# A change to a kernel

A Trainium2 kernel in Tile for eight cores. Each change is traced through the code before it is run; then its result is given, and at the end why.

## The inputs

From the reference program:

~~~python
kernel_name = 'mk_adj_resnorm_d1_adj_r2_1f7e69'
_drawn_inputs = setup_float32
def setup_float32(seed: int=0):
    np.random.seed(seed)
    _w = jnp.asarray
    def _rec_inputs():
        import jax
        import jax.numpy as jnp
        _gk = jax.random.key(0)
        x = -0.0001071 + 1.001 * jax.random.normal(jax.random.fold_in(_gk, 1), (8, 1500, 64), jnp.float32)
        _w = (1.0 + jnp.arange(1500, dtype=jnp.float32)) ** (-0.5)
        _w = _w / _w.mean()
        _pij = jnp.clip(0.0106667 * _w[:, None] * _w[None, :], 0.0, 1.0)
        _a = jax.random.uniform(jax.random.fold_in(_gk, 2), (8, 1500, 1500)) < _pij
        _af = _a.astype(jnp.float32)
        adj = _af
        return (x, adj)
    x, adj = _rec_inputs()
    def _L0_gnn_setup():
        import jax, jax.numpy as jnp
        import numpy as np
        B, N, F = (2, 1500, 64)
        H, OUT, ATT = (4, 16, 16)
        DENSITY = 0.01
        key = jax.random.key(0)
        ks = jax.random.split(key, 6)
        h = jax.random.normal(ks[0], (B, N, F), dtype=jnp.float32)
        a = (jax.random.uniform(ks[1], (B, N, N)) < DENSITY).astype(jnp.float32)
        glorot = lambda k, shape: jax.random.uniform(k, shape, jnp.float32, -1.0, 1.0) * jnp.sqrt(6.0 / (shape[-2] + shape[-1]))
        kernel = glorot(ks[2], (H, F, OUT))
        attention_kernel = glorot(ks[3], (H, F, ATT))
        attention_kernel_2 = glorot(ks[4], (H, F, ATT))
        bias = jax.random.normal(ks[5], (1, 1, H, OUT), dtype=jnp.float32) * 0.01
        return {'h': h, 'a': a, 'kernel': kernel, 'attention_kernel': attention_kernel, 'attention_kernel_2': attention_kernel_2, 'bias': bias}
    _L0_gnn_all = _L0_gnn_setup()
    _L0_gnn_in = {k: v for k, v in _L0_gnn_all.items() if k in ('kernel', 'attention_kernel', 'attention_kernel_2', 'bias')}
    del _L0_gnn_all
    return {'x': x, 'adj': adj, 'L0_gnn_kernel': _L0_gnn_in['kernel'], 'L0_gnn_attention_kernel': _L0_gnn_in['attention_kernel'], 'L0_gnn_attention_kernel_2': _L0_gnn_in['attention_kernel_2'], 'L0_gnn_bias': _L0_gnn_in['bias']}
def setup_float32(seed=0):
    import zlib
    import numpy as np
    out = dict(_drawn_inputs(seed))
    spreads = {}
    factors = {'L0_gnn_bias': 7.56}
    for name, (base, spread) in spreads.items():
        noise = np.random.default_rng([zlib.crc32(name.encode()), seed]).standard_normal(out[name].shape)
        drawn = base * np.exp(spread * noise) if base else spread * noise
        out[name] = jnp.asarray(drawn.astype(out[name].dtype))
    for name, factor in factors.items():
        out[name] = (out[name] * factor).astype(out[name].dtype)
    return out
def setup_inputs():
    return {k: jnp.asarray(v).astype(jnp.bfloat16) for k, v in setup_float32(0).items()}
~~~

## The kernel

This version passes the check below.

~~~python
import concourse.bass as bass
import concourse.tile as tile
from concourse import mybir
F32 = mybir.dt.float32
BF16 = mybir.dt.bfloat16
ACTF = mybir.ActivationFunctionType
OP = mybir.AluOpType
AX = mybir.AxisListType
N = 1500
NT = 12
CH = [(0, 512), (512, 512), (1024, 476)]
PSC = 2.0 ** -11
SHIFT = 25.6
def input_shard_spec():
    b = ("core_a", "core_b", "hbm")
    return {"x": (b, None, None), "adj": (b, None, None)}
def kernel(tc, ins, outs):
    nc = tc.nc
    x, adj = ins["x"], ins["adj"]
    kern, k1, k2, bias = (ins["L0_gnn_kernel"], ins["L0_gnn_attention_kernel"],
                          ins["L0_gnn_attention_kernel_2"], ins["L0_gnn_bias"])
    out = outs[0]
    ms = [min(128 * t, N - 128) for t in range(NT)]
    with (
        tc.sbuf_pool(name="const", bufs=1) as cp,
        tc.sbuf_pool(name="work", bufs=3) as wp,
        tc.sbuf_pool(name="fin", bufs=2) as fp,
        tc.psum_pool(name="zp", bufs=3) as zp,
        tc.psum_pool(name="ap", bufs=1) as ap_,
        tc.psum_pool(name="mp", bufs=1) as mp,
    ):
        xn = cp.tile([128, 3, 4, 64], BF16, name="xn")
        nc.vector.memset(xn[:, 2], 0.0)
        for c, (n0, w) in enumerate(CH):
            nc.scalar.dma_start(out=xn[0:w // 4, c], in_=x[0, n0:n0 + w, :].rearrange("(p j) f -> p j f", j=4))
        ws = cp.tile([65, 4, 32], BF16, name="ws")
        wo = cp.tile([65, 4, 32], BF16, name="wo")
        wf = cp.tile([65, 4, 32], BF16, name="wf")
        for t_, src, cval in ((ws, k1, -8704.0), (wo, k2, 1.0), (wf, kern, 1.0)):
            nc.gpsimd.memset(t_[:], 0.0)
            nc.scalar.dma_start(out=t_[0:64, :, 0:16], in_=src[:, :, :].rearrange("h f d -> f h d"))
            nc.gpsimd.memset(t_[64:65, :, 16:17], cval)
        bb = cp.tile([128, 64], BF16, name="bb")
        nc.scalar.dma_start(out=bb[:], in_=bias[0].rearrange("o h d -> o (h d)").to_broadcast((128, 64)) if False else bias[0, :, :, :].rearrange("o h d -> o (h d)").broadcast_to((128, 64)))
        at = cp.tile([128, NT, 1504], BF16, name="at")
        atx = cp.tile([128, NT, 16], BF16, name="atx")
        for (n0, n1) in ((0, 512), (512, 1024), (1024, 1488)):
            for b0, b1 in ((0, 4), (4, 8), (8, 11)):
                nc.sync.dma_start_transpose(out=at[:, b0:b1, n0:n1], in_=adj[0, n0:n1, 128 * b0:128 * b1])
            nc.sync.dma_start_transpose(out=at[:, 11:12, n0:n1], in_=adj[0, n0:n1, N - 128:N])
        nc.sync.dma_start_transpose(out=atx[:, 0:11, :], in_=adj[0, N - 16:N, 0:1408])
        nc.sync.dma_start_transpose(out=atx[:, 11:12, :], in_=adj[0, N - 16:N, N - 128:N])
        nc.gpsimd.tensor_copy(at[:, :, 1488:1500], atx[:, :, 4:16])
        idb = cp.tile([128, 128], BF16, name="idb")
        nc.gpsimd.memset(idb[:], 0.0)
        nc.gpsimd.affine_select(out=idb[:], in_=idb[:], compare_op=OP.not_equal, fill=1.0, base=0,
                                pattern=[[-1, 128]], channel_multiplier=1)
        idf = cp.tile([128, 128], F32, name="idf")
        nc.gpsimd.tensor_copy(idf[:], idb[:])
        nshift = cp.tile([128, 1], F32, name="nshift")
        nc.vector.memset(nshift[:], 0.2 / PSC)
        mhalf = cp.tile([128, 4], F32, name="mhalf")
        nc.vector.memset(mhalf[:], -0.5)
        xT = cp.tile([65, N], BF16, name="xT")
        nc.gpsimd.memset(xT[64:65, :], 1.0)
        fs1 = cp.tile([128, N], BF16, name="fs1")
        fs2 = cp.tile([128, N], BF16, name="fs2")
        fo = cp.tile([128, N], BF16, name="fo")
        ft = cp.tile([128, NT, 4, 32], BF16, name="ft")
        for c, (n0, w) in enumerate(CH):
            pt = mp.tile([64, 4, 128], BF16, name="pt", tag="m")
            for j in range(4):
                nc.tensor.transpose(pt[:, j, :], xn[:, c, j, :], idb[:])
            nc.vector.tensor_copy(xT[0:64, n0:n0 + w].rearrange("f (p j) -> f j p", j=4), pt[:, :, 0:w // 4])
        for c, (n0, w) in enumerate(CH):
            pp = zp.tile([128, 2, 512], F32, name="pp", tag="z")
            nc.tensor.matmul(pp[:, 0, 0:w], lhsT=ws[:].rearrange("f h d -> f (h d)"), rhs=xT[:, n0:n0 + w], start=True, stop=True)
            nc.tensor.matmul(pp[:, 1, 0:w], lhsT=wo[:].rearrange("f h d -> f (h d)"), rhs=xT[:, n0:n0 + w], start=True, stop=True)
            nc.scalar.mul(fs1[:, n0:n0 + w], pp[:, 0, 0:w], PSC)
            nc.vector.tensor_copy(fo[:, n0:n0 + w], pp[:, 1, 0:w])
            nc.scalar.mul(fs2[:, n0:n0 + w], pp[:, 0, 0:w], PSC * 0.25)
        for g in range(3):
            pf = zp.tile([128, 4, 4, 32], F32, name="pf", tag="z")
            for k in range(4):
                t = 4 * g + k
                nc.tensor.matmul(pf[:, k].rearrange("p h d -> p (h d)"), lhsT=xT[:, ms[t]:ms[t] + 128],
                                 rhs=wf[:].rearrange("f h d -> f (h d)"), start=True, stop=True)
            nc.vector.tensor_copy(ft[:, 4 * g:4 * g + 4], pf[:])
        nc.vector.memset(ft[0:36, 11], 0.0)
        res = cp.tile([128, 3, 4, 64], BF16, name="res")
        nc.vector.memset(res[:, 2], 0.0)
        u = 0
        for c, (n0, w) in enumerate(CH):
            agg = ap_.tile([128, 512], F32, name="agg", tag="agg")
            for t in range(NT):
                for p in range(2):
                    z = zp.tile([128, 2, 512], F32, name="z", tag="z")
                    for i in range(2):
                        h = 2 * p + i
                        nc.tensor.matmul(z[:, i, 0:w], lhsT=fo[32 * h:32 * h + 16, ms[t]:ms[t] + 128],
                                         rhs=fs1[32 * h:32 * h + 16, n0:n0 + w], start=True, stop=True)
                    wt = wp.tile([128, 2, 512], BF16, name="wt", tag="wt", bufs=4)
                    am = at[:, t:t + 1, n0:n0 + w].to_broadcast((128, 2, w)) if False else at[:, t:t + 1, n0:n0 + w].broadcast_to((128, 2, w))
                    onact = u % 8 == 7
                    if onact:
                        nc.scalar.activation(z[:, :, 0:w], z[:, :, 0:w], ACTF.Relu)
                    else:
                        nc.vector.scalar_tensor_tensor(z[:, :, 0:w], z[:, :, 0:w], 0.0, am, OP.max, OP.add)
                    for i in range(2):
                        h = 2 * p + i
                        nc.tensor.matmul(z[:, i, 0:w], lhsT=fo[32 * h:32 * h + 17, ms[t]:ms[t] + 128],
                                         rhs=fs2[32 * h:32 * h + 17, n0:n0 + w], start=False, stop=True,
                                         skip_group_check=True)
                    if onact:
                        w0 = wp.tile([128, 2, 512], BF16, name="w0", tag="w0", bufs=2)
                        nc.scalar.activation(w0[:, :, 0:w], z[:, :, 0:w], ACTF.Exp, scale=0.2 / PSC, bias=nshift[:])
                        nc.gpsimd.tensor_tensor(wt[:, :, 0:w], w0[:, :, 0:w], am, OP.mult)
                    else:
                        nc.scalar.activation(wt[:, :, 0:w], z[:, :, 0:w], ACTF.Exp, scale=0.2 / PSC)
                    for i in range(2):
                        h = 2 * p + i
                        nc.tensor.matmul(agg[32 * h:32 * h + 32, 0:w], lhsT=ft[:, t, h, :], rhs=wt[:, i, 0:w],
                                         start=(t == 0), stop=(t == NT - 1), skip_group_check=True)
                    u += 1
            np_ = w // 4
            asb = fp.tile([128, 512], F32, name="asb")
            nc.vector.tensor_copy(asb[:, 0:w], agg[:, 0:w])
            T = mp.tile([128, 4, 4, 32], F32, name="T", tag="m")
            for j in range(4):
                nc.tensor.transpose(T[0:np_, j].rearrange("p h d -> p (h d)"),
                                    asb[:, 0:w].rearrange("q (p j) -> q j p", j=4)[:, j, :], idf[:])
            rc = fp.tile([128, 4, 4, 1], F32, name="rc")
            nc.vector.tensor_scalar_max(rc[0:np_], T[0:np_, :, :, 16:17], 1e-30)
            nc.vector.reciprocal(rc[0:np_], rc[0:np_])
            y = fp.tile([128, 4, 64], F32, name="y")
            yv = y[:].rearrange("p j (h d) -> p j h d", h=4)
            nc.vector.tensor_tensor(yv[0:np_], T[0:np_, :, :, 0:16], rc[0:np_].broadcast_to((np_, 4, 4, 16)), OP.mult)
            bbv = bb[0:np_].rearrange("p (o d) -> p o d", o=1).broadcast_to((np_, 4, 64))
            nc.vector.tensor_tensor(y[0:np_], y[0:np_], bbv, OP.add)
            nc.vector.scalar_tensor_tensor(y[0:np_], y[0:np_], 0.0, xn[0:np_, c], OP.max, OP.add)
            st = fp.tile([128, 4], F32, name="st")
            nc.vector.reduce_sum(st[0:np_], y[0:np_], axis=AX.X)
            nc.vector.tensor_scalar_mul(st[0:np_], st[0:np_], 1.0 / 64)
            sv = lambda a: a[0:np_].rearrange("p (j o) -> p j o", o=1).broadcast_to((np_, 4, 64))
            nc.vector.tensor_tensor(y[0:np_], y[0:np_], sv(st), OP.subtract)
            sq = fp.tile([128, 4, 64], F32, name="sq")
            nc.vector.tensor_tensor(sq[0:np_], y[0:np_], y[0:np_], OP.mult)
            vr = fp.tile([128, 4], F32, name="vr")
            nc.vector.reduce_sum(vr[0:np_], sq[0:np_], axis=AX.X)
            nc.vector.tensor_scalar(vr[0:np_], vr[0:np_], 1.0 / 64, 1e-5, OP.mult, OP.add)
            rs = fp.tile([128, 4], F32, name="rs")
            nc.gpsimd.tensor_tensor(rs[0:np_], vr[0:np_], mhalf[0:np_], OP.pow)
            nc.vector.tensor_tensor(res[0:np_, c], y[0:np_], sv(rs), OP.mult)
        every = cp.tile([128, 8, 768], BF16, name="every")
        with tc.collective(replica_groups=[list(range(8))], shared_outs=[every[:]], sems=1) as cc:
            (recv,) = cc.sems
            inc = cc.remote_dma_broadcast_einops(every[:], res[:].rearrange("p c j d -> p (c j d)"), remote_sem=recv, repeat="R p f -> S p R f")
            cc.wait_inc(recv, inc, acquire=[every[:]])
        for c, (n0, w) in enumerate(CH):
            for b in range(8):
                eng = nc.sync if b % 2 else nc.scalar
                eng.dma_start(out=out[b, n0:n0 + w, :].rearrange("(p j) d -> p j d", j=4),
                              in_=every[0:w // 4, b, 256 * c:256 * c + 256].rearrange("p (j d) -> p j d", j=4))
~~~

## The check

Each version is built for the chip and then run in the instruction-level simulator with its race detector on. The run must end, and the outputs must be finite and agree with the reference within bounds. A version can fail by a data race, a semaphore race, a deadlock, NaN or inf, wrong values, a read of memory that it has not written, or a refusal by the build. The simulator fills memory that was never written with NaN and refuses most reads of bytes that still belong to an earlier tile. Tile gives a tile its slot at its first write; tiles of one tag take their slots in the order in which the code first writes them, while other ready work may be reordered; a deadlock over slots is found when the kernel is built.

## Change 1, to the kernel above

~~~diff
--- before.py
+++ after.py
@@ -6,158 +6,341 @@
 ACTF = mybir.ActivationFunctionType
 OP = mybir.AluOpType
 AX = mybir.AxisListType
+ET = mybir.EngineType
 N = 1500
 NT = 12
 CH = [(0, 512), (512, 512), (1024, 476)]
+MS = [min(128 * t, N - 128) for t in range(NT)]
 PSC = 2.0 ** -11
-SHIFT = 25.6
+ESC = 0.2 / PSC
 def input_shard_spec():
     b = ("core_a", "core_b", "hbm")
     return {"x": (b, None, None), "adj": (b, None, None)}
+def _units():
+    pats = {
+        0: [2, 2, "ft0", 2, 2, "fo1", 2, 2, "ft1", 2, 2, "fo2", 2, 2, "ft2", 2, 2, 2, "fs1", 2, 2, 2, "fs2",
+            2, 2, 2, 1, 2, 2, 2, 1, 2],
+        1: [2, 2, 1, 2, 2, 2, 1, 2, 2, 2, "T0", 2, 2, 2, 1, 2, 2, 2, 1, 2, 2, 2, 1, 2, 2, 2, 1, 2],
+        2: [2, 2, 1, 2, 2, 2, 1, 2, 2, 2, "T1", 2, 2, 2, 1, 2, 2, 2, 1, 2, 2, 2, 1, 2, 2, 2, 1, 2],
+    }
+    units = []
+    for c in range(3):
+        heads = [(t, h) for t in range(NT) for h in range(4)]
+        for it in pats[c]:
+            if isinstance(it, int):
+                take, heads = heads[:it], heads[it:]
+                if take:
+                    units.append(("H", c, take))
+            elif it[0] == "T":
+                units.append(("T", int(it[1])))
+            else:
+                units.append(("P", it[:2], int(it[2])))
+        while heads:
+            take, heads = heads[:2], heads[2:]
+            units.append(("H", c, take))
+    return units
 def kernel(tc, ins, outs):
     nc = tc.nc
     x, adj = ins["x"], ins["adj"]
     kern, k1, k2, bias = (ins["L0_gnn_kernel"], ins["L0_gnn_attention_kernel"],
                           ins["L0_gnn_attention_kernel_2"], ins["L0_gnn_bias"])
     out = outs[0]
-    ms = [min(128 * t, N - 128) for t in range(NT)]
     with (
         tc.sbuf_pool(name="const", bufs=1) as cp,
         tc.sbuf_pool(name="work", bufs=3) as wp,
         tc.sbuf_pool(name="fin", bufs=2) as fp,
-        tc.psum_pool(name="zp", bufs=3) as zp,
+        tc.psum_pool(name="z2", bufs=3) as z2p,
+        tc.psum_pool(name="z1", bufs=1) as z1p,
         tc.psum_pool(name="ap", bufs=1) as ap_,
-        tc.psum_pool(name="mp", bufs=1) as mp,
+        tc.manual_schedule(engines={ET.PE, ET.Activation, ET.DVE}),
     ):
         xn = cp.tile([128, 3, 4, 64], BF16, name="xn")
-        nc.vector.memset(xn[:, 2], 0.0)
-        for c, (n0, w) in enumerate(CH):
-            nc.scalar.dma_start(out=xn[0:w // 4, c], in_=x[0, n0:n0 + w, :].rearrange("(p j) f -> p j f", j=4))
         ws = cp.tile([65, 4, 32], BF16, name="ws")
         wo = cp.tile([65, 4, 32], BF16, name="wo")
         wf = cp.tile([65, 4, 32], BF16, name="wf")
-        for t_, src, cval in ((ws, k1, -8704.0), (wo, k2, 1.0), (wf, kern, 1.0)):
-            nc.gpsimd.memset(t_[:], 0.0)
-            nc.scalar.dma_start(out=t_[0:64, :, 0:16], in_=src[:, :, :].rearrange("h f d -> f h d"))
-            nc.gpsimd.memset(t_[64:65, :, 16:17], cval)
-        bb = cp.tile([128, 64], BF16, name="bb")
-        nc.scalar.dma_start(out=bb[:], in_=bias[0].rearrange("o h d -> o (h d)").to_broadcast((128, 64)) if False else bias[0, :, :, :].rearrange("o h d -> o (h d)").broadcast_to((128, 64)))
+        nc.vector.memset(ws[:], 0.0)
+        nc.vector.memset(wo[:], 0.0)
+        nc.vector.memset(wf[:], 0.0)
+        nc.vector.memset(xn[:, 2], 0.0)
+        def loadx(eng, c):
+            n0, w = CH[c]
+            eng.dma_start(out=xn[0:w // 4, c], in_=x[0, n0:n0 + w, :].rearrange("(p j) f -> p j f", j=4))
+        loadx(nc.sync, 0)
+        nc.scalar.dma_start(out=ws[0:64, :, 0:16], in_=k1[:, :, :].rearrange("h f d -> f h d"))
+        nc.sync.dma_start(out=wo[0:64, :, 0:16], in_=k2[:, :, :].rearrange("h f d -> f h d"))
+        loadx(nc.scalar, 1)
+        loadx(nc.sync, 2)
+        nc.scalar.dma_start(out=wf[0:64, :, 0:16], in_=kern[:, :, :].rearrange("h f d -> f h d"))
+        nc.scalar.dma_start(out=wf[64:65, :, 0:16], in_=bias[0, :, :, :])
         at = cp.tile([128, NT, 1504], BF16, name="at")
         atx = cp.tile([128, NT, 16], BF16, name="atx")
-        for (n0, n1) in ((0, 512), (512, 1024), (1024, 1488)):
-            for b0, b1 in ((0, 4), (4, 8), (8, 11)):
+        first = [(0, 1), (1, 4), (4, 8), (8, 11)]
+        rest = [(0, 4), (4, 8), (8, 11)]
+        for ci, (n0, n1) in enumerate(((0, 512), (512, 1024), (1024, 1488))):
+            for b0, b1 in (first if ci == 0 else rest):
                 nc.sync.dma_start_transpose(out=at[:, b0:b1, n0:n1], in_=adj[0, n0:n1, 128 * b0:128 * b1])
             nc.sync.dma_start_transpose(out=at[:, 11:12, n0:n1], in_=adj[0, n0:n1, N - 128:N])
         nc.sync.dma_start_transpose(out=atx[:, 0:11, :], in_=adj[0, N - 16:N, 0:1408])
         nc.sync.dma_start_transpose(out=atx[:, 11:12, :], in_=adj[0, N - 16:N, N - 128:N])
-        nc.gpsimd.tensor_copy(at[:, :, 1488:1500], atx[:, :, 4:16])
+        warm = cp.tile([128, 512], BF16, name="warm")
+        nc.vector.memset(warm[:], 0.0)
         idb = cp.tile([128, 128], BF16, name="idb")
         nc.gpsimd.memset(idb[:], 0.0)
         nc.gpsimd.affine_select(out=idb[:], in_=idb[:], compare_op=OP.not_equal, fill=1.0, base=0,
                                 pattern=[[-1, 128]], channel_multiplier=1)
-        idf = cp.tile([128, 128], F32, name="idf")
-        nc.gpsimd.tensor_copy(idf[:], idb[:])
-        nshift = cp.tile([128, 1], F32, name="nshift")
-        nc.vector.memset(nshift[:], 0.2 / PSC)
-        mhalf = cp.tile([128, 4], F32, name="mhalf")
-        nc.vector.memset(mhalf[:], -0.5)
-        xT = cp.tile([65, N], BF16, name="xT")
-        nc.gpsimd.memset(xT[64:65, :], 1.0)
-        fs1 = cp.tile([128, N], BF16, name="fs1")
-        fs2 = cp.tile([128, N], BF16, name="fs2")
-        fo = cp.tile([128, N], BF16, name="fo")
-        ft = cp.tile([128, NT, 4, 32], BF16, name="ft")
-        for c, (n0, w) in enumerate(CH):
-            pt = mp.tile([64, 4, 128], BF16, name="pt", tag="m")
-            for j in range(4):
-                nc.tensor.transpose(pt[:, j, :], xn[:, c, j, :], idb[:])
-            nc.vector.tensor_copy(xT[0:64, n0:n0 + w].rearrange("f (p j) -> f j p", j=4), pt[:, :, 0:w // 4])
-        for c, (n0, w) in enumerate(CH):
-            pp = zp.tile([128, 2, 512], F32, name="pp", tag="z")
-            nc.tensor.matmul(pp[:, 0, 0:w], lhsT=ws[:].rearrange("f h d -> f (h d)"), rhs=xT[:, n0:n0 + w], start=True, stop=True)
-            nc.tensor.matmul(pp[:, 1, 0:w], lhsT=wo[:].rearrange("f h d -> f (h d)"), rhs=xT[:, n0:n0 + w], start=True, stop=True)
-            nc.scalar.mul(fs1[:, n0:n0 + w], pp[:, 0, 0:w], PSC)
-            nc.vector.tensor_copy(fo[:, n0:n0 + w], pp[:, 1, 0:w])
-            nc.scalar.mul(fs2[:, n0:n0 + w], pp[:, 0, 0:w], PSC * 0.25)
-        for g in range(3):
-            pf = zp.tile([128, 4, 4, 32], F32, name="pf", tag="z")
-            for k in range(4):
-                t = 4 * g + k
-                nc.tensor.matmul(pf[:, k].rearrange("p h d -> p (h d)"), lhsT=xT[:, ms[t]:ms[t] + 128],
-                                 rhs=wf[:].rearrange("f h d -> f (h d)"), start=True, stop=True)
-            nc.vector.tensor_copy(ft[:, 4 * g:4 * g + 4], pf[:])
-        nc.vector.memset(ft[0:36, 11], 0.0)
-        res = cp.tile([128, 3, 4, 64], BF16, name="res")
-        nc.vector.memset(res[:, 2], 0.0)
-        u = 0
-        for c, (n0, w) in enumerate(CH):
-            agg = ap_.tile([128, 512], F32, name="agg", tag="agg")
-            for t in range(NT):
-                for p in range(2):
-                    z = zp.tile([128, 2, 512], F32, name="z", tag="z")
-                    for i in range(2):
-                        h = 2 * p + i
-                        nc.tensor.matmul(z[:, i, 0:w], lhsT=fo[32 * h:32 * h + 16, ms[t]:ms[t] + 128],
-                                         rhs=fs1[32 * h:32 * h + 16, n0:n0 + w], start=True, stop=True)
-                    wt = wp.tile([128, 2, 512], BF16, name="wt", tag="wt", bufs=4)
-                    am = at[:, t:t + 1, n0:n0 + w].to_broadcast((128, 2, w)) if False else at[:, t:t + 1, n0:n0 + w].broadcast_to((128, 2, w))
-                    onact = u % 8 == 7
-                    if onact:
-                        nc.scalar.activation(z[:, :, 0:w], z[:, :, 0:w], ACTF.Relu)
+        cc4 = cp.tile([128, 4], F32, name="cc4")
+        nc.gpsimd.memset(cc4[:], 0.0)
+        nc.gpsimd.affine_select(out=cc4[:], in_=cc4[:], compare_op=OP.not_equal, fill=-1.0625, base=-16,
+                                pattern=[[-32, 4]], channel_multiplier=1)
+        nc.gpsimd.tensor_copy(at[:, :, 1488:1500], atx[:, :, 4:16])
+        ccol = cp.tile([128, 1], F32, name="ccol")
+        nc.vector.reduce_sum(ccol[:], cc4[:], axis=AX.X)
+        eshift = cp.tile([128, 1], F32, name="eshift")
+        nc.vector.memset(eshift[:], ESC)
+        epsc = cp.tile([128, 1], F32, name="epsc")
+        nc.vector.memset(epsc[:], 1e-5)
+        nc.vector.memset(wo[64:65, :, 16:17], 1.0)
+        nc.vector.memset(wf[64:65, :, 16:17], 1.0)
+        xT = [cp.tile([65, 512], BF16, name=f"xT{c}") for c in range(3)]
+        for c in range(3):
+            nc.vector.memset(xT[c][64:65, :], 1.0)
+        tb = cp.tile([65, 128], BF16, name="tb")
+        fs1 = [cp.tile([128, 512], BF16, name=f"fs1{c}") for c in range(3)]
+        fs2 = [cp.tile([128, 512], BF16, name=f"fs2{c}") for c in range(3)]
+        fo = [cp.tile([128, 512], BF16, name=f"fo{c}") for c in range(3)]
+        ft = [cp.tile([128, 4, 4, 32], BF16, name=f"ft{c}") for c in range(3)]
+        res = [cp.tile([128, 4, 64], BF16, name=f"res{c}") for c in range(3)]
+        nc.gpsimd.memset(res[2][:], 0.0)
+        tl = fp.tile([128, 1], F32, name="tl")
+        nc.scalar.activation(tl[:], eshift[:], ACTF.Ln)
+        nc.scalar.activation(tl[:], tl[:], ACTF.Exp, scale=-1.0)
+        def flat(wt_):
+            return wt_[:].rearrange("f h d -> f (h d)")
+        wz = z2p.tile([128, 2, 512], F32, name="wz", tag="z2")
+        for i in range(6):
+            nc.tensor.matmul(wz[:, i % 2, :], lhsT=warm[:, 0:128], rhs=warm[:], start=True, stop=True)
+        pt = z2p.tile([64, 3, 4, 128], BF16, name="pt", tag="z2")
+        for c in range(3):
+            for j in range(4):
+                nc.tensor.transpose(pt[:, c, j, :], xn[:, c, j, :], idb[:])
+        def evx(eng, c, j0, j1):
+            w4 = CH[c][1] // 4
+            o = xT[c][0:64, 0:4 * w4].rearrange("f (p j) -> f j p", j=4)[:, j0:j1]
+            i = pt[:, c, j0:j1, 0:w4]
+            eng(o, i)
+        evx(nc.vector.tensor_copy, 0, 0, 2)
+        evx(nc.scalar.copy, 0, 2, 4)
+        evx(nc.scalar.copy, 1, 0, 4)
+        evx(nc.vector.tensor_copy, 2, 0, 4)
+        nc.vector.tensor_scalar_mul(tb[64:65, :], wf[64:65].rearrange("f h d -> f (h d)"), 1e-30)
+        def proj(dst, w_, c):
+            w = CH[c][1]
+            nc.tensor.matmul(dst[:, 0:w], lhsT=flat(w_), rhs=xT[c][:, 0:w], start=True, stop=True)
+        def mkfs2(c):
+            w = CH[c][1]
+            nc.gpsimd.tensor_scalar(fs2[c][:, 0:w], fs1[c][:, 0:w], 0.25, ccol[:], OP.mult, OP.add)
+        pp = z2p.tile([128, 2, 512], F32, name="pp", tag="z2")
+        proj(pp[:, 0], ws, 0)
+        proj(pp[:, 1], wo, 0)
+        nc.scalar.mul(fs1[0][:], pp[:, 0, :], PSC)
+        nc.vector.tensor_copy(fo[0][:], pp[:, 1, :])
+        mkfs2(0)
+        units = _units()
+        U = len(units)
+        s1 = [k for k, u in enumerate(units) if u[0] == "H" and len(u[2]) == 1]
+        onact = set(s1)
+        st = [dict() for _ in units]
+        agg = [None] * 3
+        asb = [None] * 3
+        pending = []
+        def mslice(t):
+            if t < 11:
+                return t // 4, 128 * (t % 4)
+            return 2, MS[11] - 1024
+        def emit_S(k):
+            u = units[k]
+            if u[0] == "H":
+                _, c, hs = u
+                w = CH[c][1]
+                z = (z2p if len(hs) == 2 else z1p).tile([128, len(hs), 512], F32, name="z", tag=f"z{len(hs)}")
+                st[k]["z"] = z
+                for i, (t, h) in enumerate(hs):
+                    fc, o = mslice(t)
+                    nc.tensor.matmul(z[:, i, 0:w], lhsT=fo[fc][32 * h:32 * h + 32, o:o + 128],
+                                     rhs=fs1[c][32 * h:32 * h + 32, 0:w], start=True, stop=True)
+            elif u[0] == "P":
+                z = z1p.tile([128, 512], F32, name="pz", tag="z1")
+                st[k]["z"] = z
+                if u[1] == "ft":
+                    g = u[2]
+                    for q in range(4):
+                        fc, o = mslice(4 * g + q)
+                        nc.tensor.matmul(z[:, 128 * q:128 * q + 128], lhsT=xT[fc][:, o:o + 128], rhs=flat(wf),
+                                         start=True, stop=True)
+                else:
+                    proj(z, wo if u[1] == "fo" else ws, u[2])
+            else:
+                c = u[1]
+                T = z1p.tile([128, 4, 4, 32], BF16, name="T", tag="z1")
+                st[k]["z"] = T
+                transT(c, T)
+        def transT(c, T):
+            n0, w = CH[c]
+            for j in range(4):
+                nc.tensor.transpose(T[0:w // 4, j].rearrange("p h d -> p (h d)"),
+                                    asb[c][:, 0:w].rearrange("q (p j) -> q j p", j=4)[:, j, :], idb[:])
+        def amask(k):
+            _, c, hs = units[k]
+            n0, w = CH[c]
+            t0, t1 = hs[0][0], hs[-1][0]
+            a = at[:, t0:t1 + 1, n0:n0 + w]
+            if len(hs) == 2 and t0 == t1:
+                a = a.broadcast_to((128, 2, w))
+            return a
+        def emit_relu(k):
+            _, c, hs = units[k]
+            w = CH[c][1]
+            z = st[k]["z"]
+            if k in onact:
+                nc.scalar.activation(z[:, :, 0:w], z[:, :, 0:w], ACTF.Relu)
+            else:
+                nc.vector.scalar_tensor_tensor(z[:, :, 0:w], z[:, :, 0:w], 0.0, amask(k), OP.max, OP.add)
+        def emit_S2(k):
+            _, c, hs = units[k]
+            w = CH[c][1]
+            z = st[k]["z"]
+            for i, (t, h) in enumerate(hs):
+                fc, o = mslice(t)
+                nc.tensor.matmul(z[:, i, 0:w], lhsT=fo[fc][32 * h:32 * h + 32, o:o + 128],
+                                 rhs=fs2[c][32 * h:32 * h + 32, 0:w], start=False, stop=True, skip_group_check=True)
+        def emit_exp(k):
+            _, c, hs = units[k]
+            w = CH[c][1]
+            z = st[k]["z"]
+            L = len(hs)
+            wt = wp.tile([128, L, 512], BF16, name="wt", tag=f"wt{L}", bufs=8 if L == 2 else 4)
+            if k in onact:
+                w0 = wp.tile([128, L, 512], BF16, name="w0", tag="w0", bufs=2)
+                nc.scalar.activation(w0[:, :, 0:w], z[:, :, 0:w], ACTF.Exp, scale=ESC, bias=eshift[:])
+                nc.gpsimd.tensor_tensor(wt[:, :, 0:w], w0[:, :, 0:w], amask(k), OP.mult)
+            else:
+                nc.scalar.activation(wt[:, :, 0:w], z[:, :, 0:w], ACTF.Exp, scale=ESC)
+            st[k]["wt"] = wt
+            for i, (t, h) in enumerate(hs):
+                pending.append((k, c, t, h, wt[:, i, 0:w]))
+        def emit_G(item):
+            k, c, t, h, wv = item
+            w = CH[c][1]
+            if agg[c] is None:
+                agg[c] = ap_.tile([128, 512], F32, name="agg", tag="agg")
+                nc.tensor.matmul(agg[c][:, 0:w], lhsT=tb[64:65, :], rhs=xT[c][64:65, 0:w], start=True, stop=False,
+                                 skip_group_check=True)
+            if t == 11:
+                lhsT = ft[2][:, 3, h, :]
+            else:
+                lhsT = ft[t // 4][:, t % 4, h, :]
+            nc.tensor.matmul(agg[c][32 * h:32 * h + 32, 0:w], lhsT=lhsT, rhs=wv, start=False,
+                             stop=(t == NT - 1), skip_group_check=True)
+        def emit_asb(c):
+            w = CH[c][1]
+            asb[c] = fp.tile([128, 512], BF16, name="asb")
+            if c == 2:
+                hw = w // 2
+                nc.vector.tensor_copy(asb[c][:, 0:hw], agg[c][:, 0:hw])
+                nc.scalar.copy(asb[c][:, hw:w], agg[c][:, hw:w])
+            else:
+                nc.vector.tensor_copy(asb[c][:, 0:w], agg[c][:, 0:w])
+        def finalize(c, T):
+            P = CH[c][1] // 4
+            rc = fp.tile([128, 16, 1], F32, name="rc")
+            Tm = T[0:P].rearrange("p j h d -> p (j h) d")
+            nc.vector.reciprocal(rc[0:P], Tm[:, :, 16:17])
+            y = fp.tile([128, 4, 64], F32, name="y")
+            yv = y[0:P].rearrange("p j (h d) -> p (j h) d", h=4)
+            nc.vector.scalar_tensor_tensor(yv, Tm[:, :, 0:16], 0.0, rc[0:P].broadcast_to((P, 16, 16)), OP.max, OP.mult)
+            nc.vector.tensor_tensor(y[0:P], y[0:P], xn[0:P, c], OP.add)
+            bs = fp.tile([128, 4, 6], F32, name="bs")
+            mv = fp.tile([128, 4, 2], F32, name="mv")
+            for j in range(4):
+                nc.vector.bn_stats(bs[0:P, j], y[0:P, j])
+            for j in range(4):
+                nc.vector.bn_aggr(mv[0:P, j], bs[0:P, j])
+            rs = fp.tile([128, 4, 1], F32, name="rs")
+            nc.scalar.activation(rs[0:P], mv[0:P, :, 1:2], ACTF.Ln, bias=epsc[0:P])
+            nc.scalar.activation(rs[0:P], rs[0:P], ACTF.Exp, scale=-0.5)
+            for j in range(4):
+                nc.vector.tensor_scalar(res[c][0:P, j], y[0:P, j], mv[0:P, j, 0:1], rs[0:P, j], OP.subtract, OP.mult)
+        every = [cp.tile([128, 8, 256], BF16, name=f"every{c}") for c in range(3)]
+        def exchange(c):
+            n0, w = CH[c]
+            with tc.collective(replica_groups=[list(range(8))], shared_outs=[every[c][:]], sems=1) as cc:
+                (recv,) = cc.sems
+                inc = cc.remote_dma_broadcast_einops(every[c][:], res[c][:].rearrange("p j d -> p (j d)"),
+                                                     remote_sem=recv, repeat="R p f -> S p R f")
+                cc.wait_inc(recv, inc, acquire=[every[c][:]])
+            nc.sync.dma_start(out=out[:, n0:n0 + w, :].rearrange("b (p j) d -> p b (j d)", j=4),
+                              in_=every[c][0:w // 4])
+        last = {c: max(k for k, u in enumerate(units) if u[0] == "H" and u[1] == c) for c in range(3)}
+        flushed = -1
+        LEAD = 3
+        for k in range(LEAD):
+            emit_S(k)
+        if 0 in onact:
+            emit_relu(0)
+        for k in range(U + 6):
+            kind = units[k][0] if k < U else None
+            if kind == "H":
+                if k not in onact:
+                    emit_relu(k)
+            for c in range(3):
+                if flushed >= c and asb[c] is None and k >= last[c] + 4:
+                    emit_asb(c)
+            if kind == "H":
+                emit_S2(k)
+            if k + 1 < U and units[k + 1][0] == "H" and k + 1 in onact:
+                emit_relu(k + 1)
+            if kind == "H":
+                emit_exp(k)
+            elif kind == "P":
+                _, what, c = units[k]
+                z = st[k]["z"]
+                if what == "ft":
+                    nc.vector.tensor_copy(ft[c][:].rearrange("p t h d -> p (t h d)"), z[:])
+                    if c == 2:
+                        nc.vector.memset(ft[2][0:36, 3], 0.0)
+                else:
+                    w = CH[c][1]
+                    if what == "fo":
+                        nc.scalar.copy(fo[c][:, 0:w], z[:, 0:w])
                     else:
-                        nc.vector.scalar_tensor_tensor(z[:, :, 0:w], z[:, :, 0:w], 0.0, am, OP.max, OP.add)
-                    for i in range(2):
-                        h = 2 * p + i
-                        nc.tensor.matmul(z[:, i, 0:w], lhsT=fo[32 * h:32 * h + 17, ms[t]:ms[t] + 128],
-                                         rhs=fs2[32 * h:32 * h + 17, n0:n0 + w], start=False, stop=True,
-                                         skip_group_check=True)
-                    if onact:
-                        w0 = wp.tile([128, 2, 512], BF16, name="w0", tag="w0", bufs=2)
-                        nc.scalar.activation(w0[:, :, 0:w], z[:, :, 0:w], ACTF.Exp, scale=0.2 / PSC, bias=nshift[:])
-                        nc.gpsimd.tensor_tensor(wt[:, :, 0:w], w0[:, :, 0:w], am, OP.mult)
-                    else:
-                        nc.scalar.activation(wt[:, :, 0:w], z[:, :, 0:w], ACTF.Exp, scale=0.2 / PSC)
-                    for i in range(2):
-                        h = 2 * p + i
-                        nc.tensor.matmul(agg[32 * h:32 * h + 32, 0:w], lhsT=ft[:, t, h, :], rhs=wt[:, i, 0:w],
-                                         start=(t == 0), stop=(t == NT - 1), skip_group_check=True)
-                    u += 1
-            np_ = w // 4
-            asb = fp.tile([128, 512], F32, name="asb")
-            nc.vector.tensor_copy(asb[:, 0:w], agg[:, 0:w])
-            T = mp.tile([128, 4, 4, 32], F32, name="T", tag="m")
-            for j in range(4):
-                nc.tensor.transpose(T[0:np_, j].rearrange("p h d -> p (h d)"),
-                                    asb[:, 0:w].rearrange("q (p j) -> q j p", j=4)[:, j, :], idf[:])
-            rc = fp.tile([128, 4, 4, 1], F32, name="rc")
-            nc.vector.tensor_scalar_max(rc[0:np_], T[0:np_, :, :, 16:17], 1e-30)
-            nc.vector.reciprocal(rc[0:np_], rc[0:np_])
-            y = fp.tile([128, 4, 64], F32, name="y")
-            yv = y[:].rearrange("p j (h d) -> p j h d", h=4)
-            nc.vector.tensor_tensor(yv[0:np_], T[0:np_, :, :, 0:16], rc[0:np_].broadcast_to((np_, 4, 4, 16)), OP.mult)
-            bbv = bb[0:np_].rearrange("p (o d) -> p o d", o=1).broadcast_to((np_, 4, 64))
-            nc.vector.tensor_tensor(y[0:np_], y[0:np_], bbv, OP.add)
-            nc.vector.scalar_tensor_tensor(y[0:np_], y[0:np_], 0.0, xn[0:np_, c], OP.max, OP.add)
-            st = fp.tile([128, 4], F32, name="st")
-            nc.vector.reduce_sum(st[0:np_], y[0:np_], axis=AX.X)
-            nc.vector.tensor_scalar_mul(st[0:np_], st[0:np_], 1.0 / 64)
-            sv = lambda a: a[0:np_].rearrange("p (j o) -> p j o", o=1).broadcast_to((np_, 4, 64))
-            nc.vector.tensor_tensor(y[0:np_], y[0:np_], sv(st), OP.subtract)
-            sq = fp.tile([128, 4, 64], F32, name="sq")
-            nc.vector.tensor_tensor(sq[0:np_], y[0:np_], y[0:np_], OP.mult)
-            vr = fp.tile([128, 4], F32, name="vr")
-            nc.vector.reduce_sum(vr[0:np_], sq[0:np_], axis=AX.X)
-            nc.vector.tensor_scalar(vr[0:np_], vr[0:np_], 1.0 / 64, 1e-5, OP.mult, OP.add)
-            rs = fp.tile([128, 4], F32, name="rs")
-            nc.gpsimd.tensor_tensor(rs[0:np_], vr[0:np_], mhalf[0:np_], OP.pow)
-            nc.vector.tensor_tensor(res[0:np_, c], y[0:np_], sv(rs), OP.mult)
-        every = cp.tile([128, 8, 768], BF16, name="every")
-        with tc.collective(replica_groups=[list(range(8))], shared_outs=[every[:]], sems=1) as cc:
-            (recv,) = cc.sems
-            inc = cc.remote_dma_broadcast_einops(every[:], res[:].rearrange("p c j d -> p (c j d)"), remote_sem=recv, repeat="R p f -> S p R f")
-            cc.wait_inc(recv, inc, acquire=[every[:]])
-        for c, (n0, w) in enumerate(CH):
-            for b in range(8):
-                eng = nc.sync if b % 2 else nc.scalar
-                eng.dma_start(out=out[b, n0:n0 + w, :].rearrange("(p j) d -> p j d", j=4),
-                              in_=every[0:w // 4, b, 256 * c:256 * c + 256].rearrange("p (j d) -> p j d", j=4))
+                        nc.scalar.mul(fs1[c][:, 0:w], z[:, 0:w], PSC)
+                        mkfs2(c)
+            elif kind == "T":
+                finalize(units[k][1], st[k]["z"])
+                exchange(units[k][1])
+            if k + LEAD < U:
+                emit_S(k + LEAD)
+            def ready(it):
+                lag = 3 if it[0] in onact else 2
+                c = it[1]
+                return it[0] + lag <= k and (c == 0 or asb[c - 1] is not None)
+            while pending and ready(pending[0]):
+                c = pending[0][1]
+                n = 0
+                while n < 4 and n < len(pending) and ready(pending[n]) and pending[n][1] == c:
+                    n += 1
+                if n < 4 and not (k >= last[c] + 3):
+                    break
+                for it in pending[:n]:
+                    emit_G(it)
+                del pending[:n]
+                if not any(it[1] == c for it in pending) and k >= last[c]:
+                    flushed = c
+        while pending:
+            emit_G(pending.pop(0))
+        if asb[2] is None:
+            emit_asb(2)
+        T = z1p.tile([128, 4, 4, 32], BF16, name="T", tag="z1")
+        transT(2, T)
+        finalize(2, T)
+        exchange(2)
~~~

### Trace

1. Diff inventory, in order.
 - `MS`, `ESC`, `_units()`: a unit list replaces the nested loops.
 - Pools: `z2` 3 bufs, `z1` 1, `ap` 1; `mp` goes. PE, ACT and DVE come under `manual_schedule`.
 - Loads: memsets on DVE, the bias goes into `wf[64:65,:,0:16]`, `bb` goes, and one transpose is split in two.
 - Constants: `cc4`, `ccol`, `eshift`, `epsc`, `tb`, `warm`; `idf`, `mhalf` and `nshift` go.
 - `xT`, `fs1`, `fs2`, `fo`, `ft`, `res` become per-chunk tiles.
 - Prologue: `wz`, `pt`, `pp` in tag `z2`, and `mkfs2` on GpSimd.
 - Main pipeline: `emit_S`, `emit_relu`, `emit_S2`, `emit_exp`, `emit_G`, `emit_asb`.
 - Finalize: bf16 `asb`/`T`, `bn_stats`, Ln/Exp for rsqrt.
 - Three exchanges with `every[c]` in place of one.

2. PSUM space. A `z2` tile is [2,512] fp32 = 4096 B, 2 banks, times 3 = 6. `pt` is 3·4·128·2 = 3072 B and fits in 2 banks. `z1` is 1 bank, `agg` 1. The total is 8 of 8. Chunks 0 and 1 of `pt` fill bytes 0..2047 and chunk 2 starts at 2048, so no transpose output crosses a bank.

3. Unit counts. Chunk 0 has twos 2+2+2+2+2+3+3+3+3+1 = 23 and ones 2, so 48 heads; units 0..31. Chunks 1 and 2 have 21 twos and 6 ones, again 48, in 28 units each. `last` = 31, 59, 87 and U = 88. No trailing `while heads` units appear. `it[:2]` and `int(it[2])` parse "fs1" as ("fs",1).

4. Can the `z1` slot deadlock under fixed order? S(k+3) is written after the last reader of unit k, so `z1` units must be at least 3 apart. Chunk 0 has them at 2,5,8,11,14,18,22,26,30; chunk 1 at 34,38,42(T0),46,50,54,58; chunk 2 at 62,66,70,... The smallest gap is 3. For `z2`, after exp(k) only k+1, k+2, k+3 are live, which is three slots. In the prologue S(0), S(1) and unit 3 follow `wz`, `pt` and `pp`, whose readers are all written earlier. Closed.

5. First reads of late operands. `fo1` is copied at k=5; head 16 (t=4) is the ninth two, unit 12, whose S is written at k=9. `fo2` is copied at k=11; t=8 begins in unit 23, S at k=20. `fs1[1]` comes at 18 against S(32) at k=29; `fs1[2]` at 22 against S(60) at 57. `ft0` is copied at k=2, and the first G group needs units 0 and 1 ready, k=3. `ft1` is at 8 against unit 12; `ft2` at 14 against unit 23. Slices: t=11 gives offset 1372−1024 = 348, ending at 476, exactly what `xT[2]` and `fo[2]` hold.

6. Score arithmetic. `ws` row 64 is all zero, so `fs1` rows 32h+16..31 are zero. `wo[64,h,16]=1` makes `fo` row 32h+16 one. The first product over 32 rows gains 1·0. `cc4` is filled where p−16−32h = 0, so `ccol` is −1.0625 at those rows; the old value was −8704/2048·0.25 = −1.0625. Rows 17..31 of `fo` are zero. Masked-in gives (1−1.0625)·409.6 = −25.6 and the ACT route −435.2+409.6 = −25.6. The scores match the old ones.

7. Accumulation bits. The second matmul has `start=False` after an ACT or DVE rewrite. The Trainium skill's PSUM page says those engines leave the bits alone, and each head has its own bank, so the bits from S are set and it adds. Pairs use the same row tile 32h for S and S2 in one bank.

8. `agg` seed: `tb[64:65,:]` with `xT[c][64:65]`, K=1, M=128, `start=True`, clears and sets all four quadrants. Could it collide with the next G matmul as a different row tile? The next uses all 128 rows, including that row group; the PSUM page's hazard is between row tiles of one tiling mode, which this is not. The seed is 1e-30·[bias,1], so an empty row gives bias, as the old code did, and the denominator is never zero. Bias inside `ft` gives Σα(f+b)/Σα = agg+b. `memset(ft[2][0:36,3])` removes the duplicated rows 1372..1407.

9. Flush of `agg` and T timing. Chunk 0: unit 31 is ready at 33, `flushed=0` by 33, or at the latest 34. `emit_asb(0)` is at k=35; S(42), which transposes `asb[0]`, is written at 39. Chunk 1: asb at 63, S(70) at 67. G of the next chunk requires `asb[c-1] is not None`, so `agg` with one slot is read before its next first write. At the end, k runs to 93, `asb[2]` is made at 91, and the tail guards cover the rest.

10. Does `wt2` with 8 bufs starve? At k=35 units 32 and 33 flush. At k=38 the group from 34 (one head), 35 and half of 36 goes. Only a handful of pairs wait, below eight. `w0` is used only by one-head units at least four apart. Closed.

11. Masks. For a pair that straddles tiles, (t,3),(t+1,0), `at[:, t0:t1+1]` has two entries; for the same t it is broadcast. The GpSimd multiply reads only SBUF.

12. Prologue layouts. `evx` writes every j of each chunk over w//4 columns, and row 64 is set for all. `xn[:,2]` is zeroed before its 119-partition load. ACT and DVE both read a bank of `pt`, and halves of one `agg` bank in `emit_asb(2)`; the framework serialises two engines on a same-bank pair within a tensor.

13. Finalize. `T` bf16 matches `asb` and `idb`, with even run lengths of 128, which suits the PSUM page's 2-byte transpose pairing. `rc` is [P,16,1] from column 16. max(num,0)·rc equals relu because the denominator is positive. bn statistics give mean and population variance; exp(−0.5·ln(v+1e-5)) is the rsqrt. Rounding numerator and denominator to bf16 costs about 0.4% each on a term added to x before normalisation, small beside a bf16 output check.

14. Exchanges. `res[2]` is zeroed wholly; `res[0]` and `res[1]` fill 128 partitions. Each core sends before it waits, in the same order 0,1,2, so a GpSimd stall at the wait ends when peers send. Might a fast peer's second increment meet the first wait? Each collective names its own `recv` and its own `every[c]`; how its semaphore is assigned is not in the printed lines. DMA transposes are serialised against remote sends by the framework. The output rearrangement `p b (j d)` matches `every[c][0:w//4]`.

15. Weighing. No certain fault was met. The riskiest new access is S(42)/S(70) reading `asb` and the single `z1` slot under fixed order; `k >= last[c] + 4` and the spacing of at least 3 close it. The residual risks are the three collectives inside the manual schedule and the bf16 `asb`. The forecast is a pass.

Verdict before the run: it passes the check (chance of passing: 77 in 100).

### Result

The version passed the check.

## Why change 1 passed

A near version deadlocked:

~~~text
concourse.bass_interp.DeadlockException: Deadlock detected!
Tile z_488 (needed by I-489, InstMatmult from kernel.py::169) is waiting for a slot of tag 'z1' of pool 'z1' (bufs=1); all of that tag's slots are held by z_472.
If the tiles on a line above must be live at the same time, raise bufs= for their tag or give some of them another tag.
Core 0, ins I-490, InstMatmult from kernel.py::242 deadlocked waiting for instruction I-489, InstMatmult from kernel.py::169 to start in instruction I-490
Core 0, ins I-491, InstMatmult from kernel.py::242 deadlocked waiting for instruction I-490, InstMatmult from kernel.py::242 to start in instruction I-491
[cut]
~~~

From that version to this one:

~~~diff
--- before.py
+++ after.py
@@ -20,7 +20,7 @@
     pats = {
         0: [2, 2, "ft0", 2, 2, "fo1", 2, 2, "ft1", 2, 2, "fo2", 2, 2, "ft2", 2, 2, 2, "fs1", 2, 2, 2, "fs2",
-            2, 2, 2, 1, 2, 2, 2, 1, 2, 2],
-        1: [1, 2, 2, 2, 1, 2, 2, 2, "T0", 2, 2, 2, 1, 2, 2, 2, 1, 2, 2, 2, 1, 2, 2, 2, 1, 2, 2, 2, 1],
-        2: [2, 2, 2, 1, 2, 2, 2, "T1", 2, 2, 2, 1, 2, 2, 2, 1, 2, 2, 2, 1, 2, 2, 2, 1, 2, 2, 1],
+            2, 2, 2, 1, 2, 2, 2, 1, 2],
+        1: [2, 2, 1, 2, 2, 2, 1, 2, 2, 2, "T0", 2, 2, 2, 1, 2, 2, 2, 1, 2, 2, 2, 1, 2, 2, 2, 1, 2],
+        2: [2, 2, 1, 2, 2, 2, 1, 2, 2, 2, "T1", 2, 2, 2, 1, 2, 2, 2, 1, 2, 2, 2, 1, 2, 2, 2, 1, 2],
     }
     units = []
~~~

The tightest place is tag `z1`, with `bufs=1`, under `manual_schedule`. The loop writes `emit_S(k + LEAD)`, with `LEAD = 3`, after the last reader of unit k. A `z1` tile is therefore free in time if the next `z1` unit stands at least 3 units later. The `_units` patterns keep this: the `z1` units are 2, 5, 8, 11, 14, 18, 22, 26, 30, then 34, 38, 42 (T0), 46 to 58 and 62 to 86 in fours.

In the near version chunk 0 still yields units 0 to 31, because its extra final 2 takes no heads and is dropped. Chunk 1 began with a 1, so unit 32 was a `z1` tile only 2 after unit 30. Its S was written at k=29, ahead of the S2 and Exp of unit 30 at k=30. On the ordered PE queue the S of 32 waited for the slot while the S2 of 30 stood behind it. The message names exactly tag `z1`, `bufs=1`, held by `z_472` and wanted by `z_488`; the recount makes these units 30 and 32, since no other two neighbouring `z1` units of the near version stand closer than 3. Starting chunk 1 with `2, 2, 1` moves that unit to 34. The rule comes from the code's order and the message.

The trace in hindsight. The forecast was right. Step 4 decided it, and its slot list recounts correctly, with a smallest gap of 3. Step 14 is false where it says "a GpSimd stall at the wait ends when peers send": by default `cc.wait_inc` executes nothing and holds no engine. Later accesses to `every[c]`, here the output DMA, wait for the count. Step 14 also left the semaphore assignment to unprinted lines. The pass settles that doubt for the simulator's race detector, and it settles the bf16 `asb` doubt for this check's bounds. How either behaves on a chip is not run.

To carry over. When a hand-ordered pipeline issues a unit's first write LEAD steps early into a one-slot tag, after the last reader of the current step's unit, list the indices of all units using that tag, across chunk seams and after empty units are dropped, and check that every gap is at least LEAD.
